# Audio tower: DCT, decayed rotary attention, sine-feature feed-forward, output projection

A Trainium2 kernel in Tile, and a series of changes to it. Each change is traced through the code, then its result is given.

The kernel takes each sequence through a DCT, layernorm, rotary attention with decay, group norm and an output product, then through a feed-forward part built from sine and cosine features. Every step is added to a `Plan` as an op with a priority key, an engine, a cost estimate and the names it reads and writes, and `emit` traces the ops in an order that those names permit. `Buffers` `A` and `B` hold the attention working set in SBUF and four PSUM banks each; `B` serves `centre` and sequence 0, and `swap` then gives its space to the pools of the feed-forward part. `ffn_round` handles one block of 32 units for up to eight sequences in a round, packing (unit, sequence) parts into slots of `ix` and `trig`, and stores its sums in `sums_d` for `output`. The framework places the semaphores from the tile accesses that it sees in traced order.

## The inputs

The reference program's inputs, by name, type and shape:

~~~text
x: float32 [32, 160000]
L0_attn_W_Q: float32 [8, 512, 64]
L0_attn_W_K: float32 [8, 512, 64]
L0_attn_W_V: float32 [8, 512, 64]
L0_attn_W_G: float32 [512, 512]
L0_attn_W_O: float32 [512, 512]
L0_attn_gn_weight: float32 [512]
L0_attn_gn_bias: float32 [512]
L0_ffn_W: float32 [256, 512]
L0_ffn_B_param: float32 [256, 512]
L0_ffn_attn_cos: float32 [256, 512]
L0_ffn_attn_sin: float32 [256, 512]
L0_ffn_proj_cos_w: float32 [512, 256]
L0_ffn_proj_sin_w: float32 [512, 256]
~~~

## The kernel

This version passes the check below. Parts that the changes do not touch are left out, as marked.

~~~python
import heapq
import math
from contextlib import ExitStack
import numpy as np
import concourse.bass as bass
import concourse.tile as tile
from concourse import mybir
from concourse._compat import with_exitstack
from concourse.masks import make_identity
F32 = mybir.dt.float32
I32 = mybir.dt.int32
I16 = mybir.dt.int16
AF = mybir.ActivationFunctionType
ALU = mybir.AluOpType
AX = mybir.AxisListType
PSUM = bass.MemoryType.PSUM
DRAM = bass.MemoryType.DRAM
P = 128
HOP = 512
H, DH = 8, 64
NF = 256
LUT = 4096
NC4 = HOP // P
EPS = 1e-5
SHARE = dict(rows=5.0, copy=2.5, norm=11.0, turn=0.7, rotary=4.2, scores=6.4, exps=1.5, head=3.5,
             pair=0.8, gate=3.5, silu=0.8, group=7.0, affine=5.0)
TIMES = dict(rows=3, copy=5, norm=2, turn=4, rotary=4, scores=4, exps=1, head=8, pair=4, gate=1,
             silu=1, group=1, affine=1)
WHOLE = sum(SHARE[k] * TIMES[k] for k in SHARE)
RING = 8
UNITS = 32
SLOT = 24
HALF = SLOT // 2
STARTS = (0, 2, 4, *range(6, 35))
AFF = -999.8
SLACK, PATIENT, QUICK = 800.0, 18000, (2, 32)
FROM, TO, LEAD, NARROW = -900.0, -899.0, 8.0, 2
NT = 3
TWO_PI32 = float(np.float32(2.0 * np.pi))
ANG = TWO_PI32 / LUT
PI32 = TWO_PI32 / 2.0
TO_IDX = float(np.float32(LUT / (2.0 * np.pi)))
RSQRT_SEED = 0x5F3759DF
DMA_NS = 500.0
class Plan:
    WAIT = 300.0
    LAND = 2500.0
    OWN = 0.8
    def __init__(self):
        self.ops = []
        self.other = {}
        self.wait = []
        self.slack = self.WAIT
    def add(self, key, eng, dur, fn, r=(), w=(), other=None):
        if other:
            self.other[len(self.ops)] = other
        self.wait.append(self.slack)
        self.ops.append((key, eng, dur, fn, tuple(r), tuple(w)))
    def named(self, name):
        return {x for o in self.ops for x in (*o[4], *o[5]) if x[0] == name}
# ... lines 61 to 77 left out
    def emit(self):
# ... lines 79 to 110 left out
        while left:
# ... lines 112 to 137 left out
            for j in after[i]:
                same = ops[j][1] == e and e != "SP"
                at[j] = max(at[j], end + (0.0 if same else self.wait[i]))
                count[j] -= 1
                if count[j] == 0:
# ... lines 143 to 145 left out
def tile_audio_tower(ctx: ExitStack, tc: tile.TileContext, t: dict, out: bass.AP):
    nc = tc.nc
    n_seq, S = t["frames"].shape[0], t["frames"].shape[3]
    STEP = (S - 1) // NT
    N = S - STEP * (NT - 1)
    assert STEP + 1 == N <= P
    ROW0 = [i * STEP for i in range(NT)]
    N_X, N_IX, N_TRIG, N_HOT, N_PA = 2, 5, 5, 4, 4
    const = ctx.enter_context(tc.tile_pool(name="const", bufs=1))
    psum = ctx.enter_context(tc.tile_pool(name="psum", bufs=1, space=PSUM))
    dram = ctx.enter_context(tc.tile_pool(name="dram", bufs=1, space=DRAM))
    ident = const.tile([P, P], F32, name="ident")
    make_identity(nc, ident)
    xT_d = dram.tile([P, NC4, n_seq * S], F32, name="xT_d")
    sums_d = dram.tile([NF // UNITS, 2, n_seq, UNITS, S], F32, name="sums_d")
    f_d = dram.tile([NF // UNITS, P, 2, NC4, UNITS], F32, name="f_d")
    wv_d = dram.tile([NC4, P, HOP], F32, name="wv_d")
    h_d = dram.tile([n_seq, S, HOP], F32, name="h_d")
    class Buffers:
        def __init__(self, name, pool, psum, n_rows=2):
# ... lines 166 to 170 left out
            def sb(key, *shape):
                return pool.tile([P, *shape], F32, name=f"{name}_{key}")
# ... lines 173 to 205 left out
            self.W = psum.tile([P, 4, 512], F32, name=f"{name}_W")
            self.sets = [self]
        def k(self, key, *i):
            return (self.name, key, *i)
        def banks(self, *i):
            return [self.k("W", x) for x in i]
        def every(self, key, n):
            return [self.k(key, x) for x in range(n)]
        def load(self, plan, key, src, r=()):
            i = self.n_ring % self.n_rows
            self.n_ring += 1
            plan.add(key, "SP", DMA_NS, lambda: nc.sync.dma_start(self.ring[i], src), r,
                     (self.k("ring", i),))
            return i
    def copy(plan, key, eng, n, dst, src, r, w):
        if eng == "ACT":
            plan.add(key, eng, 220 + 0.833 * n, lambda: nc.scalar.copy(dst, src), r, w)
        else:
            plan.add(key, eng, 160 + 1.042 * n, lambda: nc.vector.tensor_copy(dst, src), r, w,
                     (220 + 0.833 * n, lambda: nc.scalar.copy(dst, src)))
    def rsqrt(plan, key, val, r, u, kv, kr, ku, early):
        def seed():
            nc.vector.tensor_scalar(
                u.bitcast(I32), val.bitcast(I32), 1, None, ALU.logical_shift_right
            )
            nc.vector.tensor_scalar(
                r.bitcast(I32), u.bitcast(I32), -1.0, float(RSQRT_SEED), ALU.mult, ALU.add
            )
        def newton():
            for _ in range(3):
                nc.vector.scalar_tensor_tensor(u, r, -0.5, r, ALU.mult, ALU.mult)
                nc.vector.tensor_tensor(u, u, val, ALU.mult)
                nc.vector.scalar_tensor_tensor(r, u, 1.5, r, ALU.add, ALU.mult)
        def patient():
            for _ in range(3):
                nc.gpsimd.tensor_tensor(u, r, r, ALU.mult)
                nc.gpsimd.tensor_tensor(u, u, val, ALU.mult)
                nc.gpsimd.tensor_scalar(u, u, -0.5, 1.5, ALU.mult, ALU.add)
                nc.gpsimd.tensor_tensor(r, r, u, ALU.mult)
# ... lines 245 to 247 left out
        else:
            plan.add(key, "POOL", PATIENT, patient, (kv,), (kr, ku))
    def layernorm(plan, key, x, early):
        for i in range(NT):
            def stats(i=i):
                nc.vector.bn_stats(x.st[:N, i, :], x.h[:N, i, :])
                nc.vector.bn_aggr(x.mv[:N, i, :], x.st[:N, i, :])
# ... lines 255 to 271 left out
    def transposed(plan, key, x):
        for c in range(NC4):
            def go(c=c):
                for i in range(NT):
                    nc.tensor.transpose(
                        x.W[:, c, ROW0[i] : ROW0[i] + N], x.h[:N, i, c * P : (c + 1) * P],
                        ident[:N, :N],
                    )
            plan.add(key, "PE", 400, go, x.rows_of, x.banks(c))
    def rows(plan, key, x, lhsT, src, r, order=range(NT), src_r=(), banks=(0, 1, 2)):
        for c in range(NC4):
            k = x.load(plan, key, src[c], src_r)
            for to, i in zip(banks, order):
                plan.add(
                    key, "PE", 970,
                    lambda c=c, i=i, k=k, to=to: nc.tensor.matmul(
                        x.W[:N, to, :], lhsT[:, c, ROW0[i] : ROW0[i] + N], x.ring[k],
                        start=(c == 0), stop=(c == NC4 - 1)
                    ),
                    (*r, x.k("ring", k)), x.banks(to),
                )
    def columns(plan, key, x, bank, src, y=None):
        y = y or x
        k = x.load(plan, key, src)
        w = x.ring[k].rearrange("p (c n) -> p c n", n=P)
        for c in range(NC4):
            plan.add(
                key, "PE", 600,
                lambda c=c: nc.tensor.matmul(y.W[:, bank, :S], w[:, c, :], x.xnT[:, c, :],
                                             start=(c == 0), stop=(c == NC4 - 1)),
                (x.k("xnT"), x.k("ring", k)), y.banks(bank),
            )
    def attention(plan, keys, sq, x, eng, swap_m=None, early=False, quick=False):
        done = [0.0]
        plan.slack = plan.WAIT if early else SLACK
        def step(stage=None):
            if stage:
                done[0] += SHARE[stage]
            return keys(done[0] / WHOLE)
        def residual(key, load):
            for i in range(NT):
                f0 = 1 if i and not load else 0
                d, s = h_d[sq, ROW0[i] + f0 : ROW0[i] + N, :], x.h[f0:N, i, :]
                if load:
                    plan.add(key, "SP", DMA_NS, lambda d=d, s=s: nc.sync.dma_start(s, d),
                             (("h_d", sq),), x.rows_of)
                else:
                    plan.add(key, "SP", DMA_NS, lambda d=d, s=s: nc.sync.dma_start(d, s),
                             x.rows_of, (("h_d", sq),))
        hs, probs, room, us = x.rows_of, x.probs, x.room, x.every("u", 2)
        W3 = x.W[:N, :NT, :]
        plan.add(step(), "SP", DMA_NS, lambda: nc.sync.dma_start(x.u, t["frames"][sq]), (), us)
        rows(plan, step("rows"), x, x.u, t["dct"], us)
        copy(plan, step("copy"), eng, NT * HOP, x.h[:N], W3, x.banks(0, 1, 2), hs)
        residual(step(), False)
        layernorm(plan, step("norm"), x, early or quick)
        transposed(plan, step("turn"), x)
        copy(plan, step("copy"), eng, NC4 * S, x.xnT, x.W[:, :, :S], x.banks(0, 1, 2, 3), (x.k("xnT"),))
        rows(plan, step("rows"), x, x.xnT, wv_d, (x.k("xnT"),), range(NT - 1, -1, -1),
             ("wv_d",))
        copy(plan, step("copy"), eng, NT * HOP, x.v[:N], W3.rearrange("n j (g d) -> n j g d", d=P),
             x.banks(0, 1, 2), hs)
        plan.add(step(), "POOL", 4000, lambda: nc.gpsimd.memset(x.v[0:1, : NT - 1], 0.0), (), hs)
        plan.add(step(), "SP", DMA_NS, lambda: nc.sync.dma_start(x.table, t["turn_qk"]),
                 (), probs[-4:-2])
        def rotary(g):
            key = step("rotary")
            y = x.sets[g % len(x.sets)]
            qk, kq = x.qk[g % 2], x.k("u", g % 2)
            columns(plan, key, x, 0, t["wq"][g], y)
            columns(plan, key, x, 1, t["wk"][g], y)
            if swap_m is None:
                columns(plan, key, x, 2, t["wq_s"][g], y)
                columns(plan, key, x, 3, t["wk_s"][g], y)
            else:
                copy(plan, key, eng, 2 * S, x.raw, y.W[:, 0:2, :S], y.banks(0, 1), probs[-1:])
                for i in range(2):
                    plan.add(key, "PE", 600,
                             lambda i=i: nc.tensor.matmul(y.W[:, 2 + i, :S], swap_m, x.raw[:, i, :],
                                                          start=True, stop=True),
                             probs[-1:], y.banks(2 + i))
            plan.add(key, "DVE", 1500,
                     lambda: nc.vector.tensor_tensor(x.turn, y.W[:, :, :S], x.table, ALU.mult),
                     (*probs[-4:-2], *y.banks(0, 1, 2, 3)), probs[-2:])
            plan.add(key, "DVE", 870,
                     lambda: nc.vector.tensor_tensor(
                         qk, x.turn[:, 0:2], x.turn[:, 2:4], ALU.add),
                     probs[-2:], (kq,))
        def scores(g):
            key = step("scores")
            qk, kq = x.qk[g % 2], x.k("u", g % 2)
            for i in range(NT):
                z = (g * NT + i) % (2 * len(x.sets))
                b, y = z % 2 * 2, x.sets[z // 2]
                m, km = x.mx[(g * NT + i) % 2], x.k("mx", (g * NT + i) % 2)
                def go(i=i, b=b, y=y):
                    for a in range(2):
                        nc.tensor.matmul(
                            y.W[:N, b + a, :S], qk[a * DH : a * DH + DH, 0, ROW0[i] : ROW0[i] + N],
                            qk[a * DH : a * DH + DH, 1, :], start=True, stop=True)
                plan.add(key, "PE", 690, go, (kq,), y.banks(b, b + 1))
                plan.add(key, "DVE", 800,
                         lambda b=b, m=m, y=y: nc.vector.tensor_reduce(
                             m[:N], y.W[:N, b : b + 2, :S], AX.X, ALU.max),
                         y.banks(b, b + 1), (km,))
                plan.add(key, "DVE", 810,
                         lambda i=i, b=b, m=m, y=y: nc.vector.tensor_tensor(
                             x.prob[:N, 2 * g : 2 * g + 2, i, :], y.W[:N, b : b + 2, :S],
                             m[:N].unsqueeze(2).to_broadcast((N, 2, S)), ALU.subtract),
                         (km, *y.banks(b, b + 1)), probs[2 * g : 2 * g + 2])
        for half in range(2):
            for g in (2 * half, 2 * half + 1):
                rotary(g)
            for g in (2 * half, 2 * half + 1):
                scores(g)
        key = step("exps")
        for a0 in (0, H // 2):
            def exps(a0=a0):
                if eng == "DVE":
                    nc.scalar.activation(x.prob[:N, a0 : a0 + H // 2], x.prob[:N, a0 : a0 + H // 2],
                                         AF.Exp)
                for a in range(a0, a0 + H // 2):
                    for i in range(NT if eng == "ACT" else 0):
                        nc.scalar.activation(x.prob[:N, a, i, :], x.prob[:N, a, i, :], AF.Exp,
                                             accum_out=x.sm[:N, i, a : a + 1])
                if a0:
                    nc.scalar.activation(x.lu[:1, 0:1], x.lu[:1, 0:1], AF.Silu)
            plan.add(-1e9 if a0 else key, "ACT", 1400 + (7700 if eng == "ACT" else 3350), exps,
                     probs[a0 : a0 + H // 2] if early else probs if not a0 else (),
                     [*probs[a0 : a0 + H // 2], x.k("sm", a0), x.k("lu")])
        if eng == "DVE":
            for a in range(0, H, 2):
                plan.add(step(), "DVE", 2080,
                         lambda a=a: nc.vector.tensor_reduce(
                             x.sm[:N, :, a : a + 2].rearrange("p i h -> p h i"),
                             x.prob[:N, a : a + 2], AX.X, ALU.add),
                         probs[a : a + 2], (x.k("sm", a // 4 * 4),))
        for hd in range(H):
            key = step("head")
            a, d = hd, hd % 2
            y, y3 = x.sets[-1 - hd % len(x.sets)], x.sets[hd // 2 % len(x.sets)]
            plan.add(key, "SP", DMA_NS,
                     lambda hd=hd, d=d: nc.sync.dma_start(x.dec[d], t["decay"][hd]),
                     (), (us[d],))
            for jj in range(NT):
                j = NT - 1 - jj
                def go(a=a, jj=jj, j=j, y=y):
                    for i in range(NT):
                        nc.tensor.transpose(
                            y.W[:N, jj, ROW0[i] : ROW0[i] + N],
                            x.prob[:N, a, i, ROW0[j] : ROW0[j] + N], ident[:N, :N],
                        )
                plan.add(key, "PE", 400, go, (probs[a],), y.banks(jj))
            def decayed(a=a, d=d, y=y):
                window = x.dec[d][:N].rearrange("p (a s) -> p a s", a=1)
                w3 = bass.AP(
                    tensor=window.tensor, offset=window.offset,
                    ap=[list(window.ap[0]), [STEP, NT], [1, S]],
                )
                nc.vector.tensor_tensor(x.prob[:N, a], y.W[:N, :NT, :S], w3, ALU.mult)
# ... lines 432 to 435 left out
            for jj in range(NT):
                def go(g=hd // 2, jj=jj, y3=y3):
                    for b in range(2):
                        nc.tensor.matmul(
                            y3.W[b * DH : (b + 1) * DH, 3, :S],
                            x.v[:N, jj, g, b * DH : (b + 1) * DH],
                            x.prob[:N, 2 * g + b, jj, :], start=(jj == 0), stop=(jj == NT - 1))
# ... lines 443 to 455 left out
        def tables():
            nc.sync.dma_start(x.of_head, t["of_head"])
            nc.sync.dma_start(x.head_w, t["head_w"])
# ... lines 459 to 466 left out
        for i in range(NT):
            def sums(i=i):
                for c in range(NC4):
                    nc.tensor.matmul(x.W[:N, 0, i * H : (i + 1) * H],
                                     x.sqT[:, c, ROW0[i] : ROW0[i] + N], x.of_head[:, c, :],
                                     start=(c == 0), stop=(c == NC4 - 1))
            plan.add(key, "PE", 820, sums, room, x.banks(0))
        def variance():
            f = lambda tl: tl[:N].rearrange("p i h -> p (i h)")
            nc.vector.scalar_tensor_tensor(f(x.gv), f(x.sm), EPS, f(x.sm), ALU.mult, ALU.mult)
            nc.vector.scalar_tensor_tensor(
                f(x.gv), x.W[:N, 0, : NT * H], 1.0 / DH, f(x.gv), ALU.mult, ALU.add)
# ... lines 479 to 481 left out
        def factors():
            for i in range(NT):
                nc.tensor.transpose(x.W[:H, 1, ROW0[i] : ROW0[i] + N], x.gr[:N, i, :], ident[:N, :N])
# ... lines 485 to 498 left out
        for c in range(NC4):
            plan.add(key, "DVE", 530,
                     lambda c=c: nc.vector.scalar_tensor_tensor(
                         x.u[:, c, :], x.sqT[:, c, :], gnb[:, c : c + 1], x.u[:, c, :],
                         ALU.add, ALU.mult),
                     room[:2], us)
        rows(plan, step("rows"), x, x.u, t["wo"], us)
        plan.add(step("copy"), "DVE", 1760,
                 lambda: nc.vector.tensor_tensor(x.h[:N], x.h[:N], W3, ALU.add),
                 x.banks(0, 1, 2), hs)
        residual(step(), False)
        layernorm(plan, step("norm"), x, early or quick)
        transposed(plan, step("turn"), x)
        key = step("copy")
        copy(plan, key, eng, NC4 * S, x.u, x.W[:, :, :S], x.banks(0, 1, 2, 3), us)
        plan.add(key, "SP", DMA_NS,
                 lambda: nc.sync.dma_start(xT_d[:, :, sq * S : (sq + 1) * S], x.u),
                 us, (("xT_d", sq),))
    def output(plan, key, sq, x, second=False):
        plan.slack = SLACK
        room, hs, sums, us = x.room, x.rows_of, x.u, x.every("u", 2)
        hres, h, order = x.hres, x.h, (0, 1, 2)
        if second:
            wide = x.wide[:, 3 * NT * S : 3 * NT * S + 2 * NT * HOP]
            hres, h = (wide[:, i * NT * HOP : (i + 1) * NT * HOP].rearrange("p (i d) -> p i d", d=HOP)
                       for i in range(2))
            sums, us, room, hs, order = x.xnT, [x.k("xnT")], x.probs[3:5], x.probs[4:7], (3, 0, 1)
        plan.add(key, "SP", 1, lambda: None, (), us)
        for b in range(NF // UNITS):
            m, r0 = b * UNITS // P, b * UNITS % P
            plan.add(key, "SP", DMA_NS,
                     lambda m=m, r0=r0, b=b: nc.sync.dma_start(
                         sums[r0 : r0 + UNITS, 2 * m : 2 * m + 2, :],
                         sums_d[b, :, sq].rearrange("k n s -> n k s")),
                     (("sums_d", sq, b), *us), (x.k("sums", sq, b),))
        for i in range(NT):
            plan.add(
# ... lines 536 to 540 left out
        rows(plan, key, x, sums, t["proj"],
             (*us, *(x.k("sums", sq, b) for b in range(NF // UNITS))), banks=order)
        for j, n in ((0, 3),) if not second else ((0, 1), (1, 2)):
            plan.add(key, "ACT", 220 + 427 * n,
                     lambda j=j, n=n: nc.scalar.activation(
                         h[:N, j : j + n], x.W[:N, order[j] : order[j] + n, :], AF.Silu),
                     x.banks(*order[j : j + n]), hs)
        plan.add(key, "DVE", 1760,
                 lambda: nc.vector.tensor_tensor(h[:N], h[:N], hres[:N], ALU.add),
                 room, hs)
        for i in range(NT):
            f0 = 1 if i else 0
            plan.add(
                key, "SP", DMA_NS,
                lambda i=i, f0=f0: nc.sync.dma_start(
                    out[sq, ROW0[i] + f0 : ROW0[i] + N, :], h[f0:N, i, :]),
                hs, (("out", sq, i),),
            )
    pools = {}
    now = {}
    used = {}
    def new(name, i, shape, dt=F32, bufs=1, pool="work"):
        now[name, i] = pools[pool].tile(shape, dt, tag=name, name=name, bufs=bufs)
        return now[name, i]
    def place(name, bufs):
        used[name] = used.get(name, -1) + 1
        return used[name] % bufs
    def every(i):
        return [("ix", i, z) for z in range(SLOT)]
    def ffn_round(plan, k0, blk, ring):
        plan.slack = plan.WAIT
        r, sq0 = len(ring), ring[0]
        n_banks = -(-r // 4)
        inside = [min(4, r - 4 * bk) for bk in range(n_banks)]
        spread = {1: 4, 2: 2, 3: 1, 4: 1}
        full = SLOT if r > 1 else 4 * N_HOT
        slots, room = [[]], full
        for c in range(NC4):
            for n in range(UNITS):
                b0 = 0
                while b0 < r:
                    if not room:
                        slots.append([])
                        room = full
                    nb = min(room, r - b0)
                    slots[-1].append((n, c, b0, nb, full - room))
                    b0 += nb
                    room -= nb
        banks, hot, xs, fs = {}, {}, {}, {}
        key = k0
        for parts in slots:
            first, last = parts is slots[0], parts is slots[-1]
            L = sum(o[3] for o in parts)
            E = L * S
            for c in dict.fromkeys(o[1] for o in parts):
                if c not in xs:
                    y, fz = xs[c], fs[c] = place("xT", N_X), place("f", N_X)
                    plan.add(key - 10, "SP", DMA_NS,
                             lambda c=c, fz=fz: nc.sync.dma_start(
                                 new("f", fz, [P, 2, UNITS], bufs=N_X), f_d[blk, :, :, c, :]),
                             ("f_d",), (("f", fz),))
                    plan.add(key - 10, "SP", DMA_NS,
# ... lines 603 to 615 left out
            for n, c, b0, nb, at in parts:
                def index(x=x, n=n, b0=b0, nb=nb, at=at, y=xs[c], fz=fs[c]):
                    f = now["f", fz]
                    nc.vector.tensor_scalar(
                        ix[:, x[0], at * S : (at + nb) * S],
                        now["xT", y][:, b0 * S : (b0 + nb) * S],
                        f[:, 0, n : n + 1], f[:, 1, n : n + 1], ALU.mult, ALU.add)
                def index_act(x=x, n=n, b0=b0, nb=nb, at=at, y=xs[c], fz=fs[c]):
                    f = now["f", fz]
                    nc.scalar.activation(
                        ix[:, x[0], at * S : (at + nb) * S],
                        now["xT", y][:, b0 * S : (b0 + nb) * S], AF.Identity,
                        bias=f[:, 1, n : n + 1], scale=f[:, 0, n : n + 1])
                plan.add(key, "DVE", 276 + 0.521 * nb * S, index,
                         (("f", fs[c]), ("xT", xs[c])), (("ix", x[0], at),),
                         (376 + 0.834 * nb * S, index_act))
            def quarter(x=x, E=E):
                nc.vector.tensor_scalar(
                    ix[:, x[1], :E], ix[:, x[0], :E], float(LUT // 4), None, ALU.add)
            plan.add(key, "DVE", 170 + 0.26 * E, quarter, every(x[0]), every(x[1]))
            def mask(x=x, E=E):
                for i in ([slice(x[0], x[1] + 1)] if x[0] < x[1] else [slice(i, i + 1) for i in x]):
                    nc.vector.tensor_scalar(ix[:, i, :E], ix[:, i, :E], LUT - 1, LUT // 2,
                                            ALU.bitwise_and, ALU.bitwise_xor)
            plan.add(key, "DVE", 170 + 0.26 * 2 * E, mask, (), [*every(x[0]), *every(x[1])])
            for k in (1, 0):
                w = sorted(place("trig", N_TRIG) for _ in range(2))
                run = L // len(w)
                assert run * len(w) == L
                def sines(k=k, x=x, w=w, run=run, L=L):
                    if len(w) > 1:
                        o = trig[:, w[0] : w[1] + 1 : w[1] - w[0], : run * S]
                        i = ix[:, x[1 - k], : L * S].rearrange("p (h e) -> p h e", h=2)
                    else:
                        o, i = trig[:, w[0], : L * S], ix[:, x[1 - k], : L * S]
                    nc.scalar.activation(o, i, AF.Sin, bias=-PI32, scale=ANG)
                plan.add(key, "ACT", 115 + 0.8333 * E, sines, every(x[1 - k]),
                         [("trig", h) for h in w])
                if first:
                    banks[k] = [place("pa", N_PA) for _ in range(n_banks)]
                for h, z in enumerate(w):
                    mine = [(n, c, b, at + b - b0 - h * run) for n, c, b0, nb, at in parts
                            for b in range(b0, b0 + nb) if 0 <= at + b - b0 - h * run < run]
                    def go(k=k, z=z, mine=mine, first=first and h == 0):
                        if first:
                            for p in banks[k]:
                                new("pa", p, [P, 512], bufs=N_PA, pool="bank")
                        step = 4 if 1 in inside else 2
                        for some in dict.fromkeys((n // step, c) for n, c, *_ in mine):
                            for bk, p in enumerate(banks[k]):
                                q = inside[bk]
                                wide = spread[q]
                                for n, c, b, at in mine:
                                    if (n // step, c) != some or b // 4 != bk:
                                        continue
                                    g = b - 4 * bk + q * (n % wide)
                                    nc.tensor.matmul(
                                        now["pa", p][g * 32 : g * 32 + 32, :S],
                                        now["hot", hot[n // 4 * 4, c]][:, n % 4, k, :],
                                        trig[:, z, at * S : (at + 1) * S],
                                        start=(n < wide and c == 0),
                                        stop=(n >= UNITS - wide and c == NC4 - 1),
                                    )
                    plan.add(key - 1, "PE", 156 * run, go,
                             (("trig", z), *(("hot", hot[o[0] // 4 * 4, o[1]]) for o in mine)),
                             [("pa", p) for p in banks[k]])
                key += L / SLOT
                if not last:
                    continue
                for bk, p in enumerate(banks[k]):
                    q, sq = inside[bk], sq0 + 4 * bk
                    plan.add(key, "DVE", 490,
                             lambda p=p, rows=32 * q * spread[q]: nc.vector.tensor_copy(
                                 new("part", 0, [P, S])[:rows], now["pa", p][:rows, :S]),
                             (("pa", p),), ("part",),
                             (450, lambda p=p, rows=32 * q * spread[q]: nc.scalar.copy(
                                 new("part", 0, [P, S])[:rows], now["pa", p][:rows, :S])))
                    def store(k=k, q=q, sq=sq):
                        part, wide = now["part", 0], spread[q]
                        if wide == 1:
                            nc.sync.dma_start(
                                sums_d[blk, k, sq : sq + q].rearrange("q n s -> (q n) s"),
                                part[: q * 32])
                            return
                        for g in range(4):
                            b, u = g % q, g // q
                            nc.sync.dma_start(sums_d[blk, k, sq + b, u::wide],
                                              part[g * 32 + u : g * 32 + 32 : wide, :])
                    plan.add(key, "SP", DMA_NS * (4 if spread[q] > 1 else 1), store, ("part",),
                             [("sums_d", sq + b, blk) for b in range(q)])
    def load(key, *shape):
        tl = const.tile([P, *shape], F32, name=key)
        nc.sync.dma_start(tl, t[key])
        return tl
    gnb = load("gnb", NC4)
    def affine(plan, key, x):
        both = x.wide[:, : 2 * NC4 * NF]
        whole = x.wide[:, 2 * NC4 * NF : 3 * NC4 * NF].bitcast(I32)
        fs, fb = both[:, : NC4 * NF], both[:, NC4 * NF :]
        wf = x.xnT.rearrange("p c s -> p (c s)")[:, : NC4 * NF]
        probs = x.probs[:4]
        def fetch():
            for tl, key in ((fs, "fw"), (fb, "fb")):
                nc.sync.dma_start(tl.rearrange("p (c n) -> p c n", n=NF), t[key])
        plan.add(key, "SP", 2 * DMA_NS, fetch, (), probs)
        plan.add(key, "ACT", 1100, lambda: nc.scalar.activation(fs, fs, AF.Abs), (), probs)
        def go():
            nc.vector.tensor_scalar(fs, fs, 1.0, None, ALU.add)
            nc.vector.reciprocal(fs, fs)
            nc.vector.tensor_scalar(fs, fs, TO_IDX, None, ALU.mult)
            nc.vector.tensor_scalar(fb, fb, TO_IDX, None, ALU.mult)
            nc.vector.tensor_copy(whole, fb)
            nc.vector.tensor_copy(wf, whole)
            nc.vector.tensor_tensor(fb, fb, wf, ALU.subtract)
            nc.vector.tensor_scalar(whole, whole, LUT - 1, None, ALU.bitwise_and)
            nc.vector.tensor_copy(wf, whole)
            nc.vector.tensor_tensor(fb, fb, wf, ALU.add)
        plan.add(key, "DVE", 14000, go, (), [x.k("xnT"), *probs])
        def store():
            b4 = both.rearrange("p (k c n) -> p k c n", k=2, n=NF)
            for blk in range(NF // UNITS):
                nc.sync.dma_start(f_d[blk], b4[:, :, :, blk * UNITS : (blk + 1) * UNITS])
        plan.add(key, "SP", NF // UNITS * DMA_NS, store, probs, ("f_d",))
    def centre(plan, key, x):
        wide = x.wide
        w = wide[:, : NC4 * HOP].rearrange("p (c d) -> p c d", d=HOP)
        w3 = wide[:, : NC4 * HOP].rearrange("p (n e) -> p n e", e=DH)
        m = wide[:, NC4 * HOP : NC4 * HOP + NC4 * H]
        probs = x.room
        def fetch():
            for c in range(NC4):
                nc.sync.dma_start(w[:, c, :], t["wv"][c])
        plan.add(key, "SP", NC4 * DMA_NS, fetch, (), probs)
        def go():
            nc.vector.tensor_reduce(m, w3, AX.X, ALU.add)
            nc.vector.tensor_scalar(m, m, 1.0 / DH, None, ALU.mult)
            nc.vector.tensor_tensor(
                w3, w3, m.unsqueeze(2).to_broadcast((P, NC4 * H, DH)), ALU.subtract)
        plan.add(key, "DVE", 5000, go, (), probs)
        def store():
            for c in range(NC4):
                nc.sync.dma_start(wv_d[c], w[:, c, :])
        plan.add(key, "SP", NC4 * DMA_NS, store, probs, ("wv_d",))
    plan = Plan()
    inner = ExitStack()
    A = Buffers("a", const, psum)
    first = inner.enter_context(tc.tile_pool(name="early", bufs=1))
    swap_m = first.tile([P, P], F32, name="swap_m")
    for i in range(2):
        nc.vector.tensor_copy(swap_m[:, i::2], ident[:, 1 - i :: 2])
    B = Buffers("b", first,
                inner.enter_context(tc.tile_pool(name="early_psum", bufs=1, space=PSUM)), 4)
    B.sets = [B, A]
    centre(plan, -999.93, B)
    affine(plan, AFF, A)
    attention(plan, lambda x: -1000.0 + x, 0, B, "ACT", swap_m, True)
    ix = trig = None
    def swap():
        nonlocal ix, trig
        inner.close()
        pools["work"] = ctx.enter_context(tc.tile_pool(name="work", bufs=1))
        pools["bank"] = ctx.enter_context(tc.tile_pool(name="bank", bufs=1, space=PSUM))
        ix = pools["work"].tile([P, N_IX, SLOT * S], I16, name="ix")
        trig = pools["work"].tile([P, N_TRIG, HALF * S], F32, name="trig")
    plan.add(-99.0, "SP", 1, swap, (), [
        *plan.named("b"), *((z, y) for z in ("xT", "f") for y in range(N_X)), "part",
        *(("hot", z) for z in range(N_HOT)), *(("trig", z) for z in range(N_TRIG)), *(z for i in range(N_IX) for z in every(i))])
    attention(plan, lambda x: FROM + (TO - FROM) * x, 1, A, "ACT", None, True)
    life = NF // UNITS
    n_rounds = STARTS[-1] + life
    rings, key_of = [], [0.0]
    for rd in range(n_rounds):
        rings.append([q for q, st in enumerate(STARTS) if st <= rd < st + life])
        key_of.append(key_of[-1] + 2.0 * UNITS * NC4 * len(rings[-1]) / SLOT)
    times, p, k = [], 2, max(TO, 0.0)
    while p < n_seq:
        due = [(key_of[STARTS[q]] - LEAD - k) / (q - p + 1) for q in range(p, n_seq)]
        for _ in range(int(np.argmin(due)) + 1):
            times.append(k)
            k += min(due)
            p += 1
    times.append(k)
    events = []
    for rd in range(n_rounds):
        events.append((key_of[rd], 3, lambda rd=rd: ffn_round(plan, key_of[rd], rd % life, rings[rd])))
    shift = [0.0] * len(times)
    for q, st in enumerate(STARTS):
        b = int(q > 0 and STARTS[q - 1] == st)
        k = key_of[st + life] + 3 + b
        after = [i for i, y in enumerate(times[:-1]) if y >= k]
        if after:
            k = times[after[0]] + shift[after[0]]
            shift[after[0]] += 7.5
        events.append((k, 0, lambda k=k, q=q, second=b == 1 and not after: output(
            plan, k, q, A, second)))
    for i in range(len(times) - 1):
        k, e = times[i] + shift[i], times[i + 1]
        narrow = len(rings[int(np.searchsorted(key_of, k, "right")) - 1]) <= NARROW
        events.append((k, 1, lambda k=k, e=e, i=i, narrow=narrow: attention(
            plan, lambda x: k + (e - k) * x, 2 + i, A, "ACT" if narrow else "DVE",
            quick=QUICK[0] <= i + 2 < QUICK[1])))
    for _, _, go in sorted(events, key=lambda y: y[:2]):
        go()
    with tc.manual_schedule():
        plan.emit()
def _constants(S):
    f = np.float32
    k = np.arange(HOP)[:, None].astype(np.float64)
    tt = np.arange(HOP)[None, :].astype(np.float64)
    d = np.cos(np.pi * (2.0 * tt + 1.0) * k / (2.0 * HOP))
    scale = np.full((HOP, 1), np.sqrt(2.0 / HOP))
    scale[0, 0] = np.sqrt(1.0 / HOP)
    dct = (scale * d).astype(f)
    c = {"dct": _rows(dct.T)}
    half = DH // 2
    sv = ((np.arange(0, DH, 2, dtype=f) + f(0.4 * DH)) / f(1.4 * DH)).astype(f)
    power = (np.arange(S, dtype=f) / f(512)).astype(f)
    zeta = np.power(sv[None, :].astype(np.float64), power[:, None]).astype(f)
# ... lines 834 to 838 left out
    for val in (cos, sin):
        for z in (zeta, (f(1.0) / zeta).astype(f)):
            both.append(np.tile(np.repeat(val * z, 2, axis=-1).T, (2, 1)))
# ... lines 842 to 857 left out
def _features(w):
    return np.ascontiguousarray(w.reshape(-1, P, w.shape[-1]).transpose(1, 0, 2))
def _rows(w):
    return np.ascontiguousarray(w.reshape(-1, P, w.shape[-1]))
def _columns(w):
    return np.ascontiguousarray(
        w.reshape(NC4, P, NC4, P).transpose(2, 1, 0, 3)
    ).reshape(NC4, P, HOP)
def _layout(x, W_Q, W_K, W_V, W_G, W_O, gn_weight, gn_bias, W, B_param, attn_cos, attn_sin, pc, psn):
    nb, length = x.shape
    pad = HOP - length % HOP
    S = (length + pad) // HOP
    fr = np.pad(x, ((0, 0), (0, pad))).reshape(nb, S, NC4, P)
    a = {"frames": np.ascontiguousarray(fr.transpose(0, 3, 2, 1))}
    def heads(w):
        return w.transpose(1, 0, 2).reshape(HOP, H * DH)
# ... lines 874 to 891 left out
_ARGS = [
# ... lines 893 to 896 left out
def kernel(**inputs):
# ... lines 898 to 903 left out
    aps = {
        k: nc.dram_tensor(f"in_{k}", a.shape, mybir.dt.from_np(a.dtype), kind="ExternalInput").ap()
        for k, a in arrays.items()
    }
    out = nc.dram_tensor("out", (nb, S, HOP), F32, kind="ExternalOutput").ap()
# ... lines 909 to 913 left out
~~~

## The check

Each version is built for the chip and then run in the instruction-level simulator with its race detector on. The run must end, and the outputs must be finite and agree with the reference within bounds. A version can fail by a data race (a PSUM bank conflict among them), a semaphore race, a deadlock, NaN or inf, wrong values, a read of memory that it has not written, or a refusal by the build. The simulator fills memory that was never written with NaN and refuses most reads of bytes that still belong to an earlier tile. Tile gives a tile its slot at its first write; tiles of one tag take their slots in the order in which the code first writes them, while other ready work may be reordered; a deadlock over slots is found when the kernel is built.

## Change 1, to the kernel above

~~~diff
--- before.py
+++ after.py
@@ -676,7 +676,7 @@
                                         start=(n < wide and c == 0),
                                         stop=(n >= UNITS - wide and c == NC4 - 1),
                                     )
-                    plan.add(key - 1, "PE", 156 * run, go,
+                    plan.add(key - 1, "PE", 150 * run, go,
                              (("trig", z), *(("hot", hot[o[0] // 4 * 4, o[1]]) for o in mine)),
                              [("pa", p) for p in banks[k]])
                 key += L / SLOT
@@ -687,9 +687,7 @@
                     plan.add(key, "DVE", 490,
                              lambda p=p, rows=32 * q * spread[q]: nc.vector.tensor_copy(
                                  new("part", 0, [P, S])[:rows], now["pa", p][:rows, :S]),
-                             (("pa", p),), ("part",),
-                             (450, lambda p=p, rows=32 * q * spread[q]: nc.scalar.copy(
-                                 new("part", 0, [P, S])[:rows], now["pa", p][:rows, :S])))
+                             (("pa", p),), ("part",))
                     def store(k=k, q=q, sq=sq):
                         part, wide = now["part", 0], spread[q]
                         if wide == 1:
@@ -764,10 +762,9 @@
     for i in range(2):
         nc.vector.tensor_copy(swap_m[:, i::2], ident[:, 1 - i :: 2])
     B = Buffers("b", first,
-                inner.enter_context(tc.tile_pool(name="early_psum", bufs=1, space=PSUM)), 4)
-    B.sets = [B, A]
+                inner.enter_context(tc.tile_pool(name="early_psum", bufs=1, space=PSUM)))
+    affine(plan, -999.9, A)
     centre(plan, -999.93, B)
-    affine(plan, AFF, A)
     attention(plan, lambda x: -1000.0 + x, 0, B, "ACT", swap_m, True)
     ix = trig = None
     def swap():
@@ -812,8 +809,7 @@
         k, e = times[i] + shift[i], times[i + 1]
         narrow = len(rings[int(np.searchsorted(key_of, k, "right")) - 1]) <= NARROW
         events.append((k, 1, lambda k=k, e=e, i=i, narrow=narrow: attention(
-            plan, lambda x: k + (e - k) * x, 2 + i, A, "ACT" if narrow else "DVE",
-            quick=QUICK[0] <= i + 2 < QUICK[1])))
+            plan, lambda x: k + (e - k) * x, 2 + i, A, "ACT" if narrow else "DVE")))
     for _, _, go in sorted(events, key=lambda y: y[:2]):
         go()
     with tc.manual_schedule():
~~~

The change gives `B` two `ring` rows and only its own `W`, plans `affine` before `centre`, drops the ScalarE alternative for `part` and the `quick` argument, and lowers a PE cost. Two things are to be checked: whether each `load` into the two-row `B.ring` follows the last matmul reading that row, and whether layernorm's readers of `patient`'s POOL results wait for them through `kr`.

`Buffers` defaults to `n_rows=2`, and `load` takes `i = self.n_ring % self.n_rows`, so `B`'s loads alternate between rows 0 and 1, each listing `self.k("ring", i)` as written. In `rows` the load for `c` = 2 reuses the row of `c` = 0, which three matmuls list as read; in `columns` four matmuls list it. That load's `count[j]` reaches 0 only after those matmuls are emitted, and the framework, tracking the tile `ring[i]`, makes the DMA wait on PE's semaphore. A row is free whenever it is refilled. `affine` works in `A` and writes `f_d`, and `centre` works in `B` and writes `wv_d`, so their order is free.

Without `quick`, sequences 2 to 31 take `plan.add(key, "POOL", PATIENT, patient, (kv,), (kr, ku))`. `kr` is the caller's own name for `r`, so an op listing it is released by `patient`. The framework also puts a semaphore between `nc.gpsimd.tensor_tensor(r, r, u, ALU.mult)` and a later VectorE read of `r`. Inside `patient` each core rereads only its own 16 partitions; the Trainium skill's GPSIMD Engine Reference calls for a wait where a Pool instruction reads partitions that a different core wrote. The arithmetic equals `newton`'s, so both places hold.

Verdict: it passes the check.

Result: the version passed the check.

## Change 2, to the kernel above

~~~diff
--- before.py
+++ after.py
@@ -581,9 +581,9 @@
                 while b0 < r:
                     if not room:
                         slots.append([])
-                        room = full
+                        room = SLOT
                     nb = min(room, r - b0)
-                    slots[-1].append((n, c, b0, nb, full - room))
+                    slots[-1].append((n, c, b0, nb, SLOT - room))
                     b0 += nb
                     room -= nb
         banks, hot, xs, fs = {}, {}, {}, {}
@@ -628,7 +628,7 @@
                         bias=f[:, 1, n : n + 1], scale=f[:, 0, n : n + 1])
                 plan.add(key, "DVE", 276 + 0.521 * nb * S, index,
                          (("f", fs[c]), ("xT", xs[c])), (("ix", x[0], at),),
-                         (376 + 0.834 * nb * S, index_act))
+                         (220 + 0.833 * nb * S, index_act))
             def quarter(x=x, E=E):
                 nc.vector.tensor_scalar(
                     ix[:, x[1], :E], ix[:, x[0], :E], float(LUT // 4), None, ALU.add)
@@ -649,7 +649,7 @@
                     else:
                         o, i = trig[:, w[0], : L * S], ix[:, x[1 - k], : L * S]
                     nc.scalar.activation(o, i, AF.Sin, bias=-PI32, scale=ANG)
-                plan.add(key, "ACT", 115 + 0.8333 * E, sines, every(x[1 - k]),
+                plan.add(key, "ACT", 104 + 0.8333 * E, sines, every(x[1 - k]),
                          [("trig", h) for h in w])
                 if first:
                     banks[k] = [place("pa", N_PA) for _ in range(n_banks)]
@@ -676,7 +676,7 @@
                                         start=(n < wide and c == 0),
                                         stop=(n >= UNITS - wide and c == NC4 - 1),
                                     )
-                    plan.add(key - 1, "PE", 156 * run, go,
+                    plan.add(key - 1, "PE", 150 * run, go,
                              (("trig", z), *(("hot", hot[o[0] // 4 * 4, o[1]]) for o in mine)),
                              [("pa", p) for p in banks[k]])
                 key += L / SLOT
~~~

The change starts later slots of `ffn_round` with `SLOT` units of room, computes each part's offset as `SLOT - room`, and alters three cost estimates. Two things are to be checked: whether every part's `at` lies within the `L` units that `quarter`, `mask`, `sines` and `mine` cover when `r` is 1, and whether no slot needs more `hot` tiles than `N_HOT`.

`STARTS` begins 0, 2, so round 0 has the ring `[0]` and `r` is 1. `full` is then `4 * N_HOT` = 16, and the first slot opens with `room` = 16. Its first part gets `at` = `SLOT - room` = 24 - 16 = 8, and its sixteen parts take units 8 to 23. `L` sums `nb` to 16, so `E` is 16 * S. The `index` ops write units 8 to 23 of `ix[:, x[0]]`, while `quarter` reads `ix[:, x[0], :E]`, which is units 0 to 15.

Units 0 to 7 have no writer: `swap` made `ix` in space that `inner.close()` released, and this is its first round. `quarter` reads bytes still belonging to the tiles of the `early` pool, and the simulator refuses them. A chip would go wrong too, because `mine` drops units 16 to 23.

The second slot opens with 24 units, which is six groups of four `n` against `N_HOT` = 4 `hot` tiles. That second fault comes later, since the fifth and sixth of its `hot` loads reuse tiles that the first slot's matmuls read, and those matmuls follow the first slot's `quarter`.

Verdict: it reads memory that it has not written, or goes out of bounds.

Result: the version read memory that it had not written, or went out of bounds.

~~~text
RuntimeError: Attempt to read data for sbuf tensor ix_667 (id: 45) accessed memory that's potentially conflicting with
  - swap_m_96 (line 763, id: 25)
  - b_ring0_102 (line 172, id: 26)
  - b_ring1_103 (line 172, id: 27)
  - b_ring2_104 (line 172, id: 28)
~~~

## Change 3, to the kernel above

~~~diff
--- before.py
+++ after.py
@@ -331,28 +331,27 @@
              ("wv_d",))
         copy(plan, step("copy"), eng, NT * HOP, x.v[:N], W3.rearrange("n j (g d) -> n j g d", d=P),
              x.banks(0, 1, 2), hs)
-        plan.add(step(), "POOL", 4000, lambda: nc.gpsimd.memset(x.v[0:1, : NT - 1], 0.0), (), hs)
+        plan.add(step(), "POOL", 2000, lambda: nc.gpsimd.memset(x.v[0:1, : NT - 1], 0.0), (), hs)
         plan.add(step(), "SP", DMA_NS, lambda: nc.sync.dma_start(x.table, t["turn_qk"]),
                  (), probs[-4:-2])
         def rotary(g):
             key = step("rotary")
-            y = x.sets[g % len(x.sets)]
             qk, kq = x.qk[g % 2], x.k("u", g % 2)
-            columns(plan, key, x, 0, t["wq"][g], y)
-            columns(plan, key, x, 1, t["wk"][g], y)
+            columns(plan, key, x, 0, t["wq"][g])
+            columns(plan, key, x, 1, t["wk"][g])
             if swap_m is None:
-                columns(plan, key, x, 2, t["wq_s"][g], y)
-                columns(plan, key, x, 3, t["wk_s"][g], y)
+                columns(plan, key, x, 2, t["wq_s"][g])
+                columns(plan, key, x, 3, t["wk_s"][g])
             else:
-                copy(plan, key, eng, 2 * S, x.raw, y.W[:, 0:2, :S], y.banks(0, 1), probs[-1:])
+                copy(plan, key, eng, 2 * S, x.raw, x.W[:, 0:2, :S], x.banks(0, 1), probs[-1:])
                 for i in range(2):
                     plan.add(key, "PE", 600,
-                             lambda i=i: nc.tensor.matmul(y.W[:, 2 + i, :S], swap_m, x.raw[:, i, :],
+                             lambda i=i: nc.tensor.matmul(x.W[:, 2 + i, :S], swap_m, x.raw[:, i, :],
                                                           start=True, stop=True),
-                             probs[-1:], y.banks(2 + i))
+                             probs[-1:], x.banks(2 + i))
             plan.add(key, "DVE", 1500,
-                     lambda: nc.vector.tensor_tensor(x.turn, y.W[:, :, :S], x.table, ALU.mult),
-                     (*probs[-4:-2], *y.banks(0, 1, 2, 3)), probs[-2:])
+                     lambda: nc.vector.tensor_tensor(x.turn, x.W[:, :, :S], x.table, ALU.mult),
+                     (*probs[-4:-2], *x.banks(0, 1, 2, 3)), probs[-2:])
             plan.add(key, "DVE", 870,
                      lambda: nc.vector.tensor_tensor(
                          qk, x.turn[:, 0:2], x.turn[:, 2:4], ALU.add),
@@ -361,24 +360,23 @@
             key = step("scores")
             qk, kq = x.qk[g % 2], x.k("u", g % 2)
             for i in range(NT):
-                z = (g * NT + i) % (2 * len(x.sets))
-                b, y = z % 2 * 2, x.sets[z // 2]
+                b = (g * NT + i) % 2 * 2
                 m, km = x.mx[(g * NT + i) % 2], x.k("mx", (g * NT + i) % 2)
-                def go(i=i, b=b, y=y):
+                def go(i=i, b=b):
                     for a in range(2):
                         nc.tensor.matmul(
-                            y.W[:N, b + a, :S], qk[a * DH : a * DH + DH, 0, ROW0[i] : ROW0[i] + N],
+                            x.W[:N, b + a, :S], qk[a * DH : a * DH + DH, 0, ROW0[i] : ROW0[i] + N],
                             qk[a * DH : a * DH + DH, 1, :], start=True, stop=True)
-                plan.add(key, "PE", 690, go, (kq,), y.banks(b, b + 1))
+                plan.add(key, "PE", 690, go, (kq,), x.banks(b, b + 1))
                 plan.add(key, "DVE", 800,
-                         lambda b=b, m=m, y=y: nc.vector.tensor_reduce(
-                             m[:N], y.W[:N, b : b + 2, :S], AX.X, ALU.max),
-                         y.banks(b, b + 1), (km,))
+                         lambda b=b, m=m: nc.vector.tensor_reduce(
+                             m[:N], x.W[:N, b : b + 2, :S], AX.X, ALU.max),
+                         x.banks(b, b + 1), (km,))
                 plan.add(key, "DVE", 810,
-                         lambda i=i, b=b, m=m, y=y: nc.vector.tensor_tensor(
-                             x.prob[:N, 2 * g : 2 * g + 2, i, :], y.W[:N, b : b + 2, :S],
+                         lambda i=i, b=b, m=m: nc.vector.tensor_tensor(
+                             x.prob[:N, 2 * g : 2 * g + 2, i, :], x.W[:N, b : b + 2, :S],
                              m[:N].unsqueeze(2).to_broadcast((N, 2, S)), ALU.subtract),
-                         (km, *y.banks(b, b + 1)), probs[2 * g : 2 * g + 2])
+                         (km, *x.banks(b, b + 1)), probs[2 * g : 2 * g + 2])
         for half in range(2):
             for g in (2 * half, 2 * half + 1):
                 rotary(g)
@@ -397,7 +395,7 @@
                 if a0:
                     nc.scalar.activation(x.lu[:1, 0:1], x.lu[:1, 0:1], AF.Silu)
             plan.add(-1e9 if a0 else key, "ACT", 1400 + (7700 if eng == "ACT" else 3350), exps,
-                     probs[a0 : a0 + H // 2] if early else probs if not a0 else (),
+                     probs if not a0 else (),
                      [*probs[a0 : a0 + H // 2], x.k("sm", a0), x.k("lu")])
         if eng == "DVE":
             for a in range(0, H, 2):
~~~

The change makes `rotary` and `scores` use only `x.W`, makes the first `exps` of every attention read all of `probs`, and halves the memset's cost estimate. Two things are to be checked: whether every reader of an `x.W` bank finishes before the next `rotary` or `scores` matmul overwrites it, and whether the second `exps`, which lists no reads, follows the `scores` writes it exponentiates.

In `rotary` the `columns` matmuls list `x.banks(bank)` as written, and the VectorE product into `x.turn` lists all four banks as read. With `swap_m`, the copy into `x.raw` lists banks 0 and 1 as read before the two matmuls write banks 2 and 3. In `scores`, `b` alternates between 0 and 2; the matmuls write banks `b` and `b + 1`, and both the `tensor_reduce` and the subtraction list them as read. The next matmul on a bank therefore has those readers as predecessors, and the framework serializes PE with VectorE or ScalarE on the same bank with a semaphore. One `W` loses overlap only.

The first `exps` now lists all eight `probs` as read, so it follows the writes of all four `scores(g)`. The second lists no reads but writes `probs[4:8]`, names the first one read, so it comes after the first. It is therefore traced after all the `scores` writes, and the framework, which sees its reads of heads 4 to 7, makes it wait for VectorE's writes of them. Its key of `-1e9` only ranks ready ops, so heads 4 to 7 are complete when exponentiated.

Verdict: it passes the check.

Result: the version passed the check.
